# A change to a kernel

A Trainium2 kernel in raw Bass. Each change is traced through the code before it is run; then its result is given, and at the end why.

## The inputs

The reference program's inputs, by name, type and shape:

~~~text
L0_attn_x: float32 [2, 2048, 256]
L0_attn_Wq: float32 [256, 256]
L0_attn_Wk: float32 [256, 256]
L0_attn_Wv: float32 [256, 256]
L0_attn_Wu: float32 [256, 256]
L0_attn_Wo: float32 [256, 256]
L0_ffn_W_r: float32 [256, 256]
L0_ffn_W_k: float32 [256, 256]
L0_ffn_W_v: float32 [256, 256]
L0_ffn_mu_r: float32 [256]
L0_ffn_mu_k: float32 [256]
~~~

## The kernel

This version passes the check below. Parts that the changes do not touch are left out, as marked.

~~~python
from contextlib import ExitStack
import concourse.bass as bass
from concourse import mybir
F32 = mybir.dt.float32
F32R = mybir.dt.float32r
I32 = mybir.dt.int32
ALU = mybir.AluOpType
ACT = mybir.ActivationFunctionType
AX_X = mybir.AxisListType.X
P = 128
D = 256
HALVES = D // P
HEAD = 16
HEADS = D // HEAD
TILES = 4
BLOCK = TILES * P
ROW = TILES * D
BANK = 512
LN_EPS = 1e-5
NORM_EPS = 1e-12
RSQRT_MAGIC = 0x5F3759DF
NEWTON_STEPS = 3
FFN_W = ("ffn_k", "ffn_r", "ffn_v")
ATT_W = ("k", "u", "q")
FFN = [(1, b) for b in range(8)] + [(2, b) for b in range(8)]
def macaron(nc, x, w_t, mu_r, mu_k, out):
    tokens = x.shape[0]
    batches, seq = 2, tokens // 2
    NB = tokens // BLOCK
    BB = seq // BLOCK
    assert x.shape[1] == D and NB == 8 and BB == 4
    with ExitStack() as ctx:
        def sb(name, shape, dt=F32):
            return ctx.enter_context(nc.sbuf_tensor(name, shape, dt))
        def sem(name):
            return ctx.enter_context(nc.semaphore(name))
        xs = sb("xs", [P, NB * ROW])
        silu_u = sb("silu_u", [P, NB * ROW])
        q_store = sb("q_store", [P, NB, HALVES, BLOCK])
        raw_ffn = silu_u[:, 4 * ROW:4 * ROW + 2 * HALVES * D].rearrange("p (n c e) -> p n c e", n=2, c=HALVES)
        raw_att = silu_u[:, 6 * ROW:6 * ROW + 3 * HALVES * D].rearrange("p (n c e) -> p n c e", n=3, c=HALVES)
        wv = sb("wv", [P, HALVES, D])
        ffn_hi = sb("ffn_hi", [P, 3, HALVES, D], F32R)
        ffn_lo = sb("ffn_lo", [P, 3, HALVES, D], F32R)
# ... lines 45 to 48 left out
        mu = sb("mu", [P, 2, HALVES])
        one_mu = sb("one_mu", [P, 2, HALVES])
# ... lines 51 to 62 left out
        rstdA = sb("rstdA", [P, TILES])
        shiftA = sb("shiftA", [P, TILES])
        rstdB = sb("rstdB", [P, NB, TILES])
        rstd2B = sb("rstd2B", [P, NB, TILES])
        clampB = sb("clampB", [P, NB, TILES])
        xn = sb("xn", [P, TILES, D])
        halo = sb("halo", [P, 3, HALVES])
        mix = sb("mix", [P, 2, HALVES, BLOCK])
        mix_k_hi = sb("mix_k_hi", [P, HALVES, BLOCK], F32R)
        mix_k_lo = sb("mix_k_lo", [P, HALVES, BLOCK], F32R)
        mix_r_hi = sb("mix_r_hi", [P, HALVES, BLOCK], F32R)
        mix_r_lo = sb("mix_r_lo", [P, HALVES, BLOCK], F32R)
        act_k = sb("act_k", [P, HALVES, BLOCK])
        act_hi = sb("act_hi", [P, HALVES, BLOCK], F32R)
        act_lo = sb("act_lo", [P, HALVES, BLOCK], F32R)
# ... lines 78 to 92 left out
        psK = ctx.enter_context(nc.psum_tensor("psK", [P, 2, BANK], F32))
        psRV = ctx.enter_context(nc.psum_tensor("psRV", [P, 2, BANK], F32))
        psA = ctx.enter_context(nc.psum_tensor("psA", [P, 2, BANK], F32))
        psX = ctx.enter_context(nc.psum_tensor("psX", [P, 2, BANK], F32))
        s_x0 = [sem(f"s_x0_{t}") for t in range(TILES)]
        s_x_in = [sem(f"s_x_in_{b}") for b in range(NB)]
        s_w_in = {name: sem(f"s_w_in_{name}") for name in (*FFN_W, *ATT_W, "v", "o")}
        s_mu_in = sem("s_mu_in")
        s_const = sem("s_const")
        s_zero = sem("s_zero")
        s_one_mu = sem("s_one_mu")
        s_wmean = sem("s_wmean")
        s_wcen = sem("s_wcen")
        s_ffn_hi = sem("s_ffn_hi")
        s_ffn_lo = sem("s_ffn_lo")
        s_att_hi = sem("s_att_hi")
        s_att_lo = sem("s_att_lo")
        s_bnA = sem("s_bnA")
        s_aggA = sem("s_aggA")
        s_mvA = sem("s_mvA")
        s_lnA = sem("s_lnA")
        s_xn = sem("s_xn")
        s_xn0 = sem("s_xn0")
        s_tA = sem("s_tA")
        s_col0 = sem("s_col0")
        s_prev = sem("s_prev")
        s_mix = sem("s_mix")
        s_halo = sem("s_halo")
        s_hi_k = sem("s_hi_k")
        s_hi_r = sem("s_hi_r")
        s_lo_k = sem("s_lo_k")
        s_lo_r = sem("s_lo_r")
# ... lines 125 to 127 left out
        s_sq = sem("s_sq")
        s_act = sem("s_act")
        s_act_lo = sem("s_act_lo")
# ... lines 131 to 169 left out
        NEWTON_OPS = 3 + 3 * NEWTON_STEPS - 1
        LAST = len(FFN) - 1
        def row(tile, block, start=0, n=ROW):
            return tile[:, block * ROW + start:block * ROW + start + n]
        def tile_row(tile, block, t):
            return row(tile, block, t * D, D)
        def added(n):
            stage, b = FFN[n]
            return (s_x1 if stage == 1 else s_x3), 2 * (b + 1)
        def gate_of(n):
            if n > NB and n % 2:
                return k_tok[:].rearrange("p (g t) d -> p g (t d)", g=2)
            return gate[:]
        def by_head(ap):
            return ap.rearrange("p (g e) -> p g e", e=HEAD)
        def norm_half(engine, g):
            tiles = by_head(gout[:, 2 * g:2 * g + 2, :].rearrange("p t d -> p (t d)"))
            n = heads // 2
            return engine.tensor_tensor(
                tiles, tiles, head_rn[:, g * n:(g + 1) * n].unsqueeze(2).to_broadcast([P, n, HEAD]), ALU.mult)
        block = ctx.enter_context(nc.Block())
        def raw_of(i):
            return ffn_v_plain[:] if FFN_W[i] == "ffn_v" else raw_ffn[:, i, :, :]
        def weight_rows(name):
            return w_t[name].rearrange("(c p) e -> p c e", p=P)
        @block.sync
        def _(sp):
            def load_x(b):
                sp.dma_start(row(xs, b).rearrange("p (t d) -> p t d", t=TILES),
                             x[b * BLOCK:(b + 1) * BLOCK, :].rearrange("(t p) d -> p t d", p=P)
                             ).then_inc(s_x_in[b], 16)
            def store_x(b):
                sp.wait_ge(s_x3, 2 * (b + 1))
                sp.dma_start(out[b * BLOCK:(b + 1) * BLOCK, :].rearrange("(t p) d -> p t d", p=P),
                             row(xs, b).rearrange("p (t d) -> p t d", t=TILES)).then_inc(s_out, 16)
            for t in range(TILES):
                sp.dma_start(tile_row(xs, 0, t), x[t * P:(t + 1) * P, :]).then_inc(s_x0[t], 16)
            load_x(1)
            sp.dma_start(ffn_v_plain[:], weight_rows("ffn_v")).then_inc(s_w_in["ffn_v"], 16)
            for n, name in enumerate(ATT_W):
                sp.dma_start(raw_att[:, n, :, :], weight_rows(name)).then_inc(s_w_in[name], 16)
            sp.dma_start(wv[:], weight_rows("v")).then_inc(s_w_in["v"], 16)
            load_x(2)
            sp.dma_start(wo[:], weight_rows("o")).then_inc(s_w_in["o"], 16)
            for b in range(3, NB):
                load_x(b)
            for b in range(NB - 1):
                store_x(b)
            for t in range(TILES):
                sp.wait_ge(s_x3_last, t + 1)
                sp.dma_start(out[(NB - 1) * BLOCK + t * P:(NB - 1) * BLOCK + (t + 1) * P, :],
                             tile_row(xs, NB - 1, t)).then_inc(s_out, 16)
            sp.wait_ge(s_out, 16 * (NB - 1 + TILES))
        @block.gpsimd
        def _(pool):
            nc.gpsimd.memset(ident[:], 0.0).then_inc(s_const, 1)
            nc.gpsimd.memset(head_mask[:], 1.0 / HEAD).then_inc(s_const, 1)
            nc.gpsimd.memset(minus_half[:], -0.5).then_inc(s_const, 1)
            nc.gpsimd.memset(mean_w[:], 1.0 / D).then_inc(s_const, 1)
            pool.wait_ge(s_const, 4)
            nc.gpsimd.affine_select(out=ident[:], in_=ident[:], compare_op=ALU.not_equal, fill=1.0, base=0,
                                    pattern=[[-1, P]], channel_multiplier=1).then_inc(s_const, 1)
            mask = by_head(head_mask[:])
            nc.gpsimd.affine_select(out=mask, in_=mask, compare_op=ALU.is_ge, fill=0.0, base=0,
                                    pattern=[[-HEAD, P // HEAD], [0, HEAD]],
                                    channel_multiplier=1).then_inc(s_const, 1)
            pool.wait_ge(s_const, 6)
            nc.gpsimd.affine_select(out=mask, in_=mask, compare_op=ALU.is_ge, fill=0.0, base=HEAD - 1,
                                    pattern=[[HEAD, P // HEAD], [0, HEAD]],
                                    channel_multiplier=-1).then_inc(s_const, 1)
            def scales_a(n):
                pool.wait_ge(s_mvA, 2 * (n + 1))
                if n > 0:
                    pool.wait_ge(s_xn, 4 * n - 2)
                    pool.wait_ge(s_xn0, 2)
                nc.gpsimd.tensor_tensor(rstdA[:], var_epsA[:], minus_half[:], ALU.pow).then_inc(s_lnA, 1)
                pool.wait_ge(s_lnA, 2 * n + 1)
                nc.gpsimd.tensor_tensor(shiftA[:], neg_meanA[:], rstdA[:], ALU.mult).then_inc(s_lnA, 1)
            def scales_b(a):
                pool.wait_ge(s_mvB, 2 * (a + 1))
                nc.gpsimd.tensor_tensor(rstdB[:, a, :], var_epsB[:], minus_half[:], ALU.pow).then_inc(s_lnB, 1)
                pool.wait_ge(s_lnB, 2 * a + 1)
                nc.gpsimd.tensor_tensor(rstd2B[:, a, :], rstdB[:, a, :], rstdB[:, a, :],
                                        ALU.mult).then_inc(s_lnB, 1)
            def k_low(n):
                for h in range(HALVES):
                    pool.wait_ge(s_hi_k, 2 * n + h + 1)
                    nc.gpsimd.tensor_tensor(mix_k_lo[:, h, :], mix[:, 0, h, :], mix_k_hi[:, h, :].bitcast(F32),
                                            ALU.subtract).then_inc(s_lo_k, 1)
            def act_squares(n):
                for h in range(HALVES):
                    pool.wait_ge(s_act_hi, 2 * n + h + 1)
                    nc.gpsimd.tensor_tensor(act_k[:, h, :], act_k[:, h, :], act_k[:, h, :],
                                            ALU.mult).then_inc(s_sq, 1)
            def act_low(n, squares=True):
                if squares:
                    act_squares(n)
                for h in range(HALVES):
                    pool.wait_ge(s_sq, 2 * n + h + 1)
                    nc.gpsimd.tensor_tensor(act_lo[:, h, :], act_k[:, h, :], act_hi[:, h, :].bitcast(F32),
                                            ALU.subtract).then_inc(s_act_lo, 1)
            def weights_low(which):
                for i in which:
                    pool.wait_ge(s_att_hi, i + 1)
                    nc.gpsimd.tensor_tensor(att_lo[:, :, i, :], raw_att[:, i, :, :],
                                            att_hi[:, :, i, :].bitcast(F32),
                                            ALU.subtract).then_inc(s_att_lo, 1)
            def norm_second(j):
                pool.wait_ge(s_rn, j + 1)
                pool.wait_ge(s_gu, 2 * j + 2)
                norm_half(nc.gpsimd, 1).then_inc(s_gn1, 1)
            def add_ffn2(n):
                b = FFN[n][1]
                for g in range(2):
                    pool.wait_ge(s_gated, 2 * n + g + 1)
                    xb = row(xs, b, g * BANK, BANK)
                    nc.gpsimd.tensor_tensor(xb, xb, gate_of(n)[:, g, :], ALU.add).then_inc(s_x3, 1)
            scales_a(0)
            scales_a(1)
            k_low(0)
            weights_low((0, 1))
            act_low(0)
            k_low(1)
            scales_a(2)
            weights_low((2,))
            scales_b(0)
            for i in range(1, 5):
                act_low(i)
                k_low(i + 1)
                scales_a(i + 2)
                scales_b(i)
# ... lines 301 to 321 left out
                    if n + 2 <= LAST:
                        scales_a(n + 2)
                k_low(n + 1)
            add_ffn2(14)
        @block.scalar
        def _(act):
            act.dma_start(raw_ffn[:, 0, :, :], weight_rows("ffn_k")).then_inc(s_w_in["ffn_k"], 16)
            act.dma_start(mu[:, 0, :], mu_k).then_inc(s_mu_in, 16)
            act.dma_start(mu[:, 1, :], mu_r).then_inc(s_mu_in, 16)
            act.dma_start(raw_ffn[:, 1, :, :], weight_rows("ffn_r")).then_inc(s_w_in["ffn_r"], 16)
            def ffn_weight_high(i):
                act.wait_ge(s_w_in[FFN_W[i]], 16)
                nc.scalar.activation(ffn_hi[:, i, :, :], raw_of(i), ACT.Identity).then_inc(s_ffn_hi, 1)
            def att_weight_high(i):
                act.wait_ge(s_wcen, i + 1)
                nc.scalar.activation(att_hi[:, :, i, :], raw_att[:, i, :, :],
                                     ACT.Identity).then_inc(s_att_hi, 1)
            def normalize(n, tiles=range(TILES)):
                b = FFN[n][1]
                act.wait_ge(s_lnA, 2 * (n + 1))
                if n > 0:
                    act.wait_ge(s_tA, 2 * n)
                for t in tiles:
                    nc.scalar.activation(xn[:, t, :], tile_row(xs, b, t), ACT.Identity,
                                         bias=shiftA[:, t:t + 1], scale=rstdA[:, t:t + 1]).then_inc(s_xn, 1)
            def previous(n, halves=range(HALVES)):
                if n > 0:
                    act.wait_ge(s_lo_k, 2 * n)
                    act.wait_ge(s_lo_r, 2 * n)
                else:
                    act.wait_ge(s_one_mu, 1)
                for h in halves:
                    act.wait_ge(s_tA, 2 * n + h + 1)
                    for rk in range(2):
                        nc.scalar.activation(mix[:, rk, h, 1:BLOCK], psA[:, h, 0:BLOCK - 1], ACT.Copy,
                                             scale=one_mu[:, rk, h:h + 1]).then_inc(s_prev, 1)
            def mix_high(n, rk):
                hi, done, used = ((mix_k_hi, s_hi_k, s_k), (mix_r_hi, s_hi_r, s_r))[rk]
                if n > 0:
                    act.wait_ge(used, 2 * n)
                for h in range(HALVES):
                    act.wait_ge(s_mix, 4 * n + 2 * h + rk + 1)
                    nc.scalar.activation(hi[:, h, :], mix[:, rk, h, :], ACT.Identity).then_inc(done, 1)
            def activate_k(n):
                for h in range(HALVES):
                    act.wait_ge(s_k, 2 * n + h + 1)
                    if n > 0 and h == 0:
                        act.wait_ge(s_act_lo, 2 * n)
                    nc.scalar.activation(act_k[:, h, :], psK[:, h, :], ACT.Relu).then_inc(s_relu, 1)
                    if n > 0 and h == 0:
                        act.wait_ge(s_v, 2 * n)
                    act.wait_ge(s_relu, 2 * n + h + 1)
                    nc.scalar.activation(act_hi[:, h, :], act_k[:, h, :], ACT.Square).then_inc(s_act_hi, 1)
            def activate_k2(n):
                for h in range(HALVES):
                    act.wait_ge(s_k, 2 * n + h + 1)
                    if h == 0:
                        act.wait_ge(s_v, 2 * n)
                        act.wait_ge(s_act_lo, 2 * NB)
                    nc.scalar.activation(act_k[:, h, :], psK[:, h, :], ACT.Relu).then_inc(s_relu, 1)
                    act.wait_ge(s_relu, 2 * n + h + 1)
                    nc.scalar.activation(act_k[:, h, :], act_k[:, h, :], ACT.Square).then_inc(s_act, 1)
            def sigmoid_r(n, g):
                act.wait_ge(s_r, 2 * n + g + 1)
                if n > 0 and g == 0 and n != NB + 1:
                    act.wait_ge(*added(n - 2 if n > NB else n - 1))
                nc.scalar.activation(gate_of(n)[:, g, :], psRV[:, g, :], ACT.Sigmoid).then_inc(s_gate, 1)
            def x2_high(a):
                for h in range(HALVES):
                    act.wait_ge(s_tB, 2 * a + h + 1)
                    if a > 0 and h == 0:
                        act.wait_ge(s_q, 2 * a)
                    nc.scalar.activation(x2_hi[:, h, :], psX[:, h, :], ACT.Identity).then_inc(s_x2hi, 1)
            def sigmoid_u(a, t):
                act.wait_ge(s_kt, 4 * a + t + 1)
                if t == 0:
                    act.wait_ge(s_lnB, 2 * a + 1)
                    if a == 4:
                        act.wait_ge(s_att_lo, 3)
                        act.wait_ge(s_ffn_lo, 3)
                nc.scalar.activation(tile_row(silu_u, a, t), (psX, psK)[t // 2][:, t % 2, D:2 * D], ACT.Sigmoid,
                                     scale=rstdB[:, a, t:t + 1]).then_inc(s_sig, 1)
            def relu_q(a):
                for m in range(HALVES):
                    act.wait_ge(s_q, 2 * a + m + 1)
                    nc.scalar.activation(q_store[:, a, m, :], psX[:, m, :], ACT.Relu).then_inc(s_relu_q, 1)
            def square_heads(j):
                ps = psA if j < BB else psK
                for g in range(2):
                    act.wait_ge(s_o, 2 * j + g + 1)
                    if j > 0 and g == 0:
                        act.wait_ge(s_ss, 2 * j)
                    nc.scalar.activation(squares[:, g, :], ps[:, g, :], ACT.Square,
                                         scale=float(HEAD) ** -0.5).then_inc(s_squares, 1)
            def keep_g_rows(j):
                for h in range(HALVES):
                    act.wait_ge(s_tg, 2 * j + h + 1)
                    if j > 0 and h == 0:
                        act.wait_ge(s_wo, 2 * j)
                    nc.scalar.activation(g_t[:, h, :], psX[:, h, :], ACT.Identity).then_inc(s_g, 1)
            act.wait_ge(s_zero, 1)
            nc.scalar.activation(warm[:], warm[:], ACT.Sigmoid)
            ffn_weight_high(0)
            ffn_weight_high(1)
            normalize(0, tiles=(0, 1))
            previous(0)
            mix_high(0, 0)
            mix_high(0, 1)
            normalize(1)
            ffn_weight_high(2)
            att_weight_high(0)
            att_weight_high(1)
            activate_k(0)
            previous(1)
            sigmoid_r(0, 0)
            sigmoid_r(0, 1)
            mix_high(1, 0)
            mix_high(1, 1)
            normalize(2)
            att_weight_high(2)
            def front(i, nxt, a):
                activate_k(i)
                if a is not None:
                    x2_high(a)
                if nxt is not None:
                    previous(nxt)
                sigmoid_r(i, 0)
                if nxt is not None:
                    mix_high(nxt, 0)
# ... lines 451 to 514 left out
        def _(dve):
            nc.vector.memset(warm[:], 0.0).then_inc(s_zero, 1)
            nc.vector.memset(halo[:], 0.0).then_inc(s_halo, 1)
            def ffn_weight_low(i):
                dve.wait_ge(s_ffn_hi, i + 1)
                nc.vector.tensor_tensor(ffn_lo[:, i, :, :], raw_of(i), ffn_hi[:, i, :, :].bitcast(F32),
                                        ALU.subtract).then_inc(s_ffn_lo, 1)
            def center_weights(bank):
                for i, w in enumerate(((raw_att[:, 0], raw_att[:, 1]), (raw_att[:, 2], wv[:]))[bank]):
                    dve.wait_ge(s_wmean, bank + 1)
                    mean = psX[:, bank, i * D:(i + 1) * D]
                    nc.vector.tensor_tensor(w, w, mean.unsqueeze(1).to_broadcast([P, HALVES, D]),
                                            ALU.subtract).then_inc(s_wcen, 1)
            def stats_a(n):
                stage, b = FFN[n]
                if stage == 2:
                    dve.wait_ge(s_x2, 2 * (b + 1))
                elif b > 0:
                    dve.wait_ge(s_x_in[b], 16)
                if n > 0:
                    dve.wait_ge(s_mvA, 2 * n)
                for t in range(TILES):
                    if n == 0:
                        dve.wait_ge(s_x0[t], 16)
                    nc.vector.bn_stats(statsA[:, t, :], tile_row(xs, b, t)).then_inc(s_bnA, 1)
                for t in range(TILES):
                    dve.wait_ge(s_bnA, 4 * n + t + 1)
                    nc.vector.bn_aggr(meanvarA[:, t, :], statsA[:, t, :]).then_inc(s_aggA, 1)
                if n > 0:
                    dve.wait_ge(s_lnA, 2 * n)
                dve.wait_ge(s_aggA, 4 * (n + 1))
                nc.vector.tensor_scalar(var_epsA[:], meanvarA[:, :, 1], LN_EPS, None, ALU.add).then_inc(s_mvA, 1)
                nc.vector.tensor_scalar(neg_meanA[:], meanvarA[:, :, 0], -1.0, None, ALU.mult).then_inc(s_mvA, 1)
            def stats_b(a):
                dve.wait_ge(s_x1, 2 * (a + 1))
                if a > 0:
                    dve.wait_ge(s_mvB, 2 * a)
                for t in range(TILES):
                    nc.vector.bn_stats(statsB[:, t, :], tile_row(xs, a, t)).then_inc(s_bnB, 1)
                for t in range(TILES):
                    dve.wait_ge(s_bnB, 4 * a + t + 1)
                    nc.vector.bn_aggr(meanvarB[:, t, :], statsB[:, t, :]).then_inc(s_aggB, 1)
                if a > 0:
                    dve.wait_ge(s_lnB, 2 * a)
                dve.wait_ge(s_aggB, 4 * (a + 1))
                nc.vector.tensor_scalar(var_epsB[:], meanvarB[:, :, 1], LN_EPS, None, ALU.add).then_inc(s_mvB, 1)
                nc.vector.tensor_scalar(clampB[:, a, :], meanvarB[:, :, 1], LN_EPS, NORM_EPS ** 2,
                                        ALU.add, ALU.mult).then_inc(s_mvB, 1)
            def first_column(n):
                stage, b = FFN[n]
                which = 0 if b % BB == 0 else stage
                if n > 0:
                    dve.wait_ge(s_lo_k, 2 * n)
                    dve.wait_ge(s_lo_r, 2 * n)
                else:
                    dve.wait_ge(s_one_mu, 1)
                dve.wait_ge(s_halo, n + 1)
                nc.vector.tensor_tensor(mix[:, :, :, 0], one_mu[:],
                                        halo[:, which, :].unsqueeze(1).to_broadcast([P, 2, HALVES]),
                                        ALU.mult).then_inc(s_col0, 1)
            def mix_current(n, halves=range(HALVES)):
                stage, b = FFN[n]
                dve.wait_ge(s_col0, n + 1)
                for h in halves:
                    dve.wait_ge(s_prev, 4 * n + 2 * h + 2)
                    for rk in range(2):
                        m = mix[:, rk, h, :]
                        nc.vector.scalar_tensor_tensor(out=m, in0=psA[:, h, :], scalar=mu[:, rk, h:h + 1], in1=m,
                                                       op0=ALU.mult, op1=ALU.add).then_inc(s_mix, 1)
                if HALVES - 1 in halves:
                    nc.vector.tensor_copy(halo[:, stage, :], psA[:, :, BLOCK - 1]).then_inc(s_halo, 1)
            def r_low(n):
                for h in range(HALVES):
                    dve.wait_ge(s_hi_r, 2 * n + h + 1)
                    nc.vector.tensor_tensor(mix_r_lo[:, h, :], mix[:, 1, h, :], mix_r_hi[:, h, :].bitcast(F32),
                                            ALU.subtract).then_inc(s_lo_r, 1)
            def gate_ffn(n, g):
                dve.wait_ge(s_v, 2 * n + g + 1)
                nc.vector.scalar_tensor_tensor(out=gate_of(n)[:, g, :], in0=psRV[:, g, :], scalar=0.5, in1=gate_of(n)[:, g, :],
                                               op0=ALU.mult, op1=ALU.mult).then_inc(s_gated, 1)
            def add_ffn1(n, g):
                b = FFN[n][1]
                dve.wait_ge(s_gated, 2 * n + g + 1)
                xb = row(xs, b, g * BANK, BANK)
                nc.vector.tensor_tensor(xb, xb, gate_of(n)[:, g, :], ALU.add).then_inc(s_x1, 1)
            def x2_low(a):
                for h in range(HALVES):
                    dve.wait_ge(s_x2hi, 2 * a + h + 1)
                    nc.vector.tensor_tensor(x2_lo[:, h, :], psX[:, h, :], x2_hi[:, h, :].bitcast(F32),
                                            ALU.subtract).then_inc(s_x2lo, 1)
            def keep_k(a, t):
                dve.wait_ge(s_ku, 4 * a + t + 1)
                if t == 0:
                    dve.wait_ge(s_lnB, 2 * (a + 1))
                    if a > 0:
                        dve.wait_ge(s_gt, a)
                nc.vector.tensor_scalar(k_tok[:, t, :], (psX, psK)[t // 2][:, t % 2, 0:D], 0.0,
                                        rstd2B[:, a, t:t + 1], ALU.max, ALU.mult).then_inc(s_kt, 1)
            def silu(a, t):
                dve.wait_ge(s_sig, 4 * a + t + 1)
                su = tile_row(silu_u, a, t)
                nc.vector.scalar_tensor_tensor(out=su, in0=(psX, psK)[t // 2][:, t % 2, D:2 * D],
                                               scalar=rstdB[:, a, t:t + 1], in1=su, op0=ALU.mult,
                                               op1=ALU.mult).then_inc(s_silu, 1)
            def keep_g(a):
                dve.wait_ge(s_gt, a + 1)
                ps = psK[:, 0, :].rearrange("p (c e) -> p c e", c=HALVES)
                if a % BB == 0:
                    if a > 0:
                        dve.wait_ge(s_kv, a // BB)
                    nc.vector.tensor_copy(g_acc[:], ps).then_inc(s_gacc, 1)
                else:
                    dve.wait_ge(s_gacc, a)
                    nc.vector.tensor_tensor(g_acc[:], g_acc[:], ps, ALU.add).then_inc(s_gacc, 1)
            def mask_kv(batch):
                dve.wait_ge(s_kv, batch + 1)
                nc.vector.tensor_tensor(kv_bd[:, batch, :, :],
                                        (psA, psRV)[batch][:, 1, 0:D].rearrange("p (h e) -> p h e", h=HALVES),
                                        head_mask[:].unsqueeze(1).to_broadcast([P, HALVES, P]),
                                        ALU.mult).then_inc(s_kvbd, 1)
            def gate_heads(j):
                ps = psA if j < BB else psK
                for g in range(2):
                    dve.wait_ge(s_squares, 2 * j + g + 1)
                    if j > 0 and g == 0:
                        dve.wait_ge(s_tg, 2 * j)
                    nc.vector.tensor_tensor(gout[:, 2 * g:2 * g + 2, :].rearrange("p t d -> p (t d)"), ps[:, g, :],
                                            row(silu_u, j, g * BANK, BANK), ALU.mult).then_inc(s_gu, 1)
            def head_norms(j):
                n = heads // 2
                for g in range(2):
                    nc.vector.tensor_reduce(head_ss[:, g * n:(g + 1) * n], by_head(squares[:, g, :]),
                                            AX_X, ALU.add).then_inc(s_ss, 1)
                dve.wait_ge(s_ss, 2 * (j + 1))
                step = [0]
                def then(ins):
                    step[0] += 1
                    ins.then_inc(s_newton, 1)
                    dve.wait_ge(s_newton, j * NEWTON_OPS + step[0])
                ss = head_ss[:].rearrange("p (t h) -> p t h", t=TILES)
                then(nc.vector.tensor_tensor(ss, ss, clampB[:, j, :].unsqueeze(2).to_broadcast([P, TILES, HEADS]),
                                             ALU.max))
                then(nc.vector.tensor_scalar(head_half, head_ss[:].bitcast(I32), 1, None, ALU.arith_shift_right))
                then(nc.vector.tensor_scalar(head_y[:].bitcast(I32), head_half, -1.0, float(RSQRT_MAGIC),
                                             ALU.mult, ALU.add))
                if j > 0:
                    dve.wait_ge(s_gn1, j)
                for i in range(NEWTON_STEPS):
                    last = i == NEWTON_STEPS - 1
                    then(nc.vector.tensor_tensor(head_t[:], head_y[:], head_y[:], ALU.mult))
                    then(nc.vector.scalar_tensor_tensor(out=head_t[:], in0=head_t[:], scalar=-0.5, in1=head_ss[:],
                                                        op0=ALU.mult, op1=ALU.mult))
                    y = nc.vector.scalar_tensor_tensor(out=head_rn[:] if last else head_y[:], in0=head_t[:],
                                                       scalar=1.5, in1=head_y[:], op0=ALU.add, op1=ALU.mult)
                    if last:
                        y.then_inc(s_rn, 1)
                    else:
                        then(y)
                assert step[0] == NEWTON_OPS
                dve.wait_ge(s_rn, j + 1)
                norm_half(nc.vector, 0).then_inc(s_gn0, 1)
            def add_attention(j):
                for g in range(2):
                    dve.wait_ge(s_wo, 2 * j + g + 1)
                    xb = row(xs, j, g * BANK, BANK)
                    nc.vector.tensor_tensor(xb, xb, psX[:, g, :], ALU.add).then_inc(s_x2, 1)
            def finish_last():
                for t in range(TILES):
# ... lines 683 to 685 left out
                    nc.vector.scalar_tensor_tensor(out=gated, in0=(psRV, psX)[t % 2][:, t // 2, 0:D], scalar=0.5,
                                                   in1=gated, op0=ALU.mult, op1=ALU.mult).then_inc(s_gated_last, 1)
                    dve.wait_ge(s_gated_last, t + 1)
                    xb = tile_row(xs, NB - 1, t)
                    nc.vector.tensor_tensor(xb, xb, gated, ALU.add).then_inc(s_x3_last, 1)
            stats_a(0)
            ffn_weight_low(0)
            ffn_weight_low(1)
            dve.wait_ge(s_lnA, 2)
            for t in (2, 3):
                nc.vector.tensor_scalar(xn[:, t, :], tile_row(xs, 0, t), rstdA[:, t:t + 1], shiftA[:, t:t + 1],
                                        ALU.mult, ALU.add).then_inc(s_xn0, 1)
            dve.wait_ge(s_mu_in, 32)
            nc.vector.tensor_scalar(one_mu[:], mu[:], -1.0, 1.0, ALU.mult, ALU.add).then_inc(s_one_mu, 1)
            first_column(0)
            stats_a(1)
            mix_current(0)
            center_weights(0)
            r_low(0)
            ffn_weight_low(2)
            center_weights(1)
            first_column(1)
            mix_current(1)
            stats_a(2)
            gate_ffn(0, 0)
            add_ffn1(0, 0)
            gate_ffn(0, 1)
            add_ffn1(0, 1)
            r_low(1)
            stats_b(0)
            def projections(a, mixed):
                for t in range(TILES):
                    keep_k(a, t)
                    if t > 0:
                        silu(a, t - 1)
                    if t == 2 and mixed is not None:
                        r_low(mixed)
                silu(a, TILES - 1)
            for i in range(1, 7):
                if 1 < i <= 5:
                    stats_a(i + 2)
                x2_low(i - 1)
                first_column(i + 1)
                mix_current(i + 1)
                if i == 1:
                    stats_a(3)
                projections(i - 1, i + 1)
                gate_ffn(i, 0)
                add_ffn1(i, 0)
                gate_ffn(i, 1)
                add_ffn1(i, 1)
                stats_b(i)
# ... lines 738 to 752 left out
            add_attention(1)
            gate_heads(2)
            head_norms(2)
            x2_low(7)
            keep_g(6)
            stats_a(9)
            first_column(8)
            mix_current(8)
            projections(7, 8)
            gate_heads(3)
            add_attention(2)
            keep_g(7)
            stats_a(10)
            mask_kv(1)
            for n in range(8, 13):
                j = n - 5
                if n > 8:
                    gate_ffn(n - 1, 0)
                    gate_ffn(n - 1, 1)
                head_norms(j)
                if n > 8:
                    stats_a(n + 2)
                first_column(n + 1)
                mix_current(n + 1, (0,))
                mix_current(n + 1, (1,))
                if j + 1 < NB:
                    gate_heads(j + 1)
                    add_attention(j)
                r_low(n + 1)
            for n in range(13, LAST):
                gate_ffn(n - 1, 0)
                gate_ffn(n - 1, 1)
                if n == 13:
                    add_attention(NB - 1)
                    stats_a(LAST)
                first_column(n + 1)
                mix_current(n + 1)
                r_low(n + 1)
            gate_ffn(14, 0)
            gate_ffn(14, 1)
            finish_last()
        @block.tensor
        def _(pe):
            def product(dst, a_hi, a_lo, b_hi, b_lo, start, stop):
                nc.tensor.matmul(dst, a_hi, b_hi, start=start, stop=False)
                nc.tensor.matmul(dst, a_hi, b_lo, start=False, stop=False)
                return nc.tensor.matmul(dst, a_lo, b_hi, start=False, stop=stop)
            def tok(t):
                return slice(t * P, (t + 1) * P)
            def transpose_a(n, free=()):
                if n > 0:
                    pe.wait_ge(s_halo, n + 1)
                for s, v in free:
                    pe.wait_ge(s, v)
                for h in range(HALVES):
                    for t in range(TILES):
                        if h == 0 and n == 0 and t >= 2:
                            pe.wait_ge(s_xn0, t - 1)
                        elif h == 0:
                            pe.wait_ge(s_xn, t + 1 if n == 0 else 4 * n - 2 + t + 1)
                        last = nc.tensor.transpose(psA[:, h, tok(t)], xn[:, t, h * P:(h + 1) * P], ident[:])
                    last.then_inc(s_tA, 1)
            def ffn_k(n, free=()):
                for s, v in free:
                    pe.wait_ge(s, v)
                for m in range(HALVES):
                    for c in range(HALVES):
                        if m == 0:
                            pe.wait_ge(s_hi_k, 2 * n + c + 1)
                            pe.wait_ge(s_lo_k, 2 * n + c + 1)
                        last = product(psK[:, m, :], ffn_hi[:, 0, c, tok(m)], ffn_lo[:, 0, c, tok(m)],
                                       mix_k_hi[:, c, :], mix_k_lo[:, c, :], c == 0, c == HALVES - 1)
                    last.then_inc(s_k, 1)
            def ffn_r(n):
                pe.wait_ge(s_hi_r, 2 * n + 2)
                pe.wait_ge(s_lo_r, 2 * n + 2)
                if n > 0:
                    pe.wait_ge(s_gated, 2 * n)
                for t in range(TILES):
                    for c in range(HALVES):
                        last = product(psRV[:, t // 2, (t % 2) * D:(t % 2 + 1) * D], mix_r_hi[:, c, tok(t)],
                                       mix_r_lo[:, c, tok(t)], ffn_hi[:, 1, c, :], ffn_lo[:, 1, c, :],
                                       c == 0, c == HALVES - 1)
                    if t % 2:
                        last.then_inc(s_r, 1)
            def ffn_v(n):
                pe.wait_ge(s_act_lo, 2 * n + 2)
                for t in range(TILES):
                    if t % 2 == 0:
                        pe.wait_ge(s_gate, 2 * n + t // 2 + 1)
                    for c in range(HALVES):
                        last = product(psRV[:, t // 2, (t % 2) * D:(t % 2 + 1) * D], act_hi[:, c, tok(t)],
                                       act_lo[:, c, tok(t)], ffn_hi[:, 2, c, :], ffn_lo[:, 2, c, :],
                                       c == 0, c == HALVES - 1)
                    if t % 2:
                        last.then_inc(s_v, 1)
# ... lines 849 to 886 left out
            def gram(a):
                pe.wait_ge(s_kt, 4 * a + 4)
                pe.wait_ge(s_silu, 4 * a + 4)
                for f in range(HALVES):
                    for t in range(TILES):
                        last = nc.tensor.matmul(psK[:, 0, f * D:(f + 1) * D], row(xs, a, t * D + f * P, P),
                                                k_tok[:, t, :], start=(t == 0), stop=(t == TILES - 1))
                last.then_inc(s_gt, 1)
# ... lines 895 to 903 left out
            def q_of(a, free):
                for s, v in free:
                    pe.wait_ge(s, v)
                for m in range(HALVES):
                    for c in range(HALVES):
                        last = product(psX[:, m, :], att_hi[:, c, 2, tok(m)], att_lo[:, c, 2, tok(m)],
                                       x2_hi[:, c, :], x2_lo[:, c, :], c == 0, c == HALVES - 1)
                    last.then_inc(s_q, 1)
# ... lines 912 to 934 left out
            def project_out(j):
                pe.wait_ge(s_g, 2 * j + 2)
                pe.wait_ge(s_w_in["o"], 16)
                for t in range(TILES):
                    for c in range(HALVES):
                        last = nc.tensor.matmul(psX[:, t // 2, (t % 2) * D:(t % 2 + 1) * D], g_t[:, c, tok(t)],
                                                wo[:, c, :], start=(c == 0), stop=(c == HALVES - 1))
                    if t % 2:
                        last.then_inc(s_wo, 1)
            def weight_means(bank):
                names = (("k", "u"), ("q", "v"))[bank]
                for name in names:
                    pe.wait_ge(s_w_in[name], 16)
                for n in range(2):
                    w = wv[:] if names[n] == "v" else raw_att[:, 2 * bank + n]
                    for c in range(HALVES):
                        last = nc.tensor.matmul(psX[:, bank, n * D:(n + 1) * D], mean_w[:], w[:, c, :],
                                                start=(c == 0), stop=(c == HALVES - 1))
                last.then_inc(s_wmean, 1)
            def keep_clock_up(n):
                for _ in range(n):
                    nc.tensor.transpose(psRV[:, 0, 0:P], ident[:], ident[:])
            pe.wait_ge(s_const, 7)
            keep_clock_up(40)
            transpose_a(0)
            keep_clock_up(10)
            weight_means(0)
            pe.wait_ge(s_ffn_lo, 1)
            ffn_k(0)
            weight_means(1)
            transpose_a(1)
            pe.wait_ge(s_ffn_lo, 2)
            ffn_r(0)
            pe.wait_ge(s_ffn_lo, 3)
            ffn_v(0)
            ffn_k(1, [(s_relu, 2)])
            transpose_a(2)
            pe.wait_ge(s_wcen, 4)
            transpose_b(0)
            ffn_r(1)
# ... lines 975 to 1053 left out
_W = {"ffn_k": "L0_ffn_W_k", "ffn_r": "L0_ffn_W_r", "ffn_v": "L0_ffn_W_v", "k": "L0_attn_Wk",
      "v": "L0_attn_Wv", "u": "L0_attn_Wu", "q": "L0_attn_Wq", "o": "L0_attn_Wo"}
def kernel(**inputs):
# ... lines 1057 to 1066 left out
    def dram(name):
        return nc.dram_tensor(name, arrays[name].shape, F32, kind="ExternalInput").ap()
    out = nc.dram_tensor("out_dram", arrays["x_dram"].shape, F32, kind="ExternalOutput").ap()
# ... lines 1070 to 1074 left out
~~~

## The check

Each version is built for the chip and then run in the instruction-level simulator with its race detector on. The run must end, and the outputs must be finite and agree with the reference within bounds. A version can fail by a data race, a semaphore race, a deadlock, NaN or inf, wrong values, a read of memory that it has not written, or a refusal by the build. The simulator fills memory that was never written with NaN and refuses most reads of bytes that still belong to an earlier tile.

## Change 1, to the kernel above

~~~diff
--- before.py
+++ after.py
@@ -66,7 +66,7 @@
         rstd2B = sb("rstd2B", [P, NB, TILES])
         clampB = sb("clampB", [P, NB, TILES])
         xn = sb("xn", [P, TILES, D])
-        halo = sb("halo", [P, 3, HALVES])
+        halo = sb("halo", [P, 3, 2, HALVES])
         mix = sb("mix", [P, 2, HALVES, BLOCK])
         mix_k_hi = sb("mix_k_hi", [P, HALVES, BLOCK], F32R)
         mix_k_lo = sb("mix_k_lo", [P, HALVES, BLOCK], F32R)
@@ -104,7 +104,7 @@
         s_wmean = sem("s_wmean")
         s_wcen = sem("s_wcen")
         s_ffn_hi = sem("s_ffn_hi")
-        s_ffn_lo = sem("s_ffn_lo")
+        s_ffn_lo = [sem(f"s_ffn_lo_{name}") for name in FFN_W]
         s_att_hi = sem("s_att_hi")
         s_att_lo = sem("s_att_lo")
         s_bnA = sem("s_bnA")
@@ -114,7 +114,6 @@
         s_xn = sem("s_xn")
         s_xn0 = sem("s_xn0")
         s_tA = sem("s_tA")
-        s_col0 = sem("s_col0")
         s_prev = sem("s_prev")
         s_mix = sem("s_mix")
         s_halo = sem("s_halo")
@@ -176,6 +175,10 @@
         def added(n):
             stage, b = FFN[n]
             return (s_x1 if stage == 1 else s_x3), 2 * (b + 1)
+        def mix_part(n, rk, h):
+            return 4 * n + (2 * rk + h if n == 0 else 2 * h + rk) + 1
+        def prev_part(n, rk, h):
+            return mix_part(n, rk, h) + n + 1
         def gate_of(n):
             if n > NB and n % 2:
                 return k_tok[:].rearrange("p (g t) d -> p g (t d)", g=2)
@@ -202,9 +205,11 @@
                 sp.wait_ge(s_x3, 2 * (b + 1))
                 sp.dma_start(out[b * BLOCK:(b + 1) * BLOCK, :].rearrange("(t p) d -> p t d", p=P),
                              row(xs, b).rearrange("p (t d) -> p t d", t=TILES)).then_inc(s_out, 16)
-            for t in range(TILES):
+            for t in (0, 1):
                 sp.dma_start(tile_row(xs, 0, t), x[t * P:(t + 1) * P, :]).then_inc(s_x0[t], 16)
+            sp.dma_start(raw_ffn[:, 0, :, :], weight_rows("ffn_k")).then_inc(s_w_in["ffn_k"], 16)
             load_x(1)
+            sp.dma_start(raw_ffn[:, 1, :, :], weight_rows("ffn_r")).then_inc(s_w_in["ffn_r"], 16)
             sp.dma_start(ffn_v_plain[:], weight_rows("ffn_v")).then_inc(s_w_in["ffn_v"], 16)
             for n, name in enumerate(ATT_W):
                 sp.dma_start(raw_att[:, n, :, :], weight_rows(name)).then_inc(s_w_in[name], 16)
@@ -285,13 +290,18 @@
                     xb = row(xs, b, g * BANK, BANK)
                     nc.gpsimd.tensor_tensor(xb, xb, gate_of(n)[:, g, :], ALU.add).then_inc(s_x3, 1)
             scales_a(0)
+            pool.wait_ge(s_ffn_hi, 1)
+            nc.gpsimd.tensor_tensor(ffn_lo[:, 0, :, :], raw_of(0), ffn_hi[:, 0, :, :].bitcast(F32),
+                                    ALU.subtract).then_inc(s_ffn_lo[0], 1)
             scales_a(1)
-            k_low(0)
-            weights_low((0, 1))
-            act_low(0)
+            for h in range(HALVES):
+                pool.wait_ge(s_hi_r, h + 1)
+                nc.gpsimd.tensor_tensor(mix_r_lo[:, h, :], mix[:, 1, h, :], mix_r_hi[:, h, :].bitcast(F32),
+                                        ALU.subtract).then_inc(s_lo_r, 1)
+            act_squares(0)
+            scales_a(2)
             k_low(1)
-            scales_a(2)
-            weights_low((2,))
+            weights_low((0, 1, 2))
             scales_b(0)
             for i in range(1, 5):
                 act_low(i)
@@ -325,10 +335,10 @@
             add_ffn2(14)
         @block.scalar
         def _(act):
-            act.dma_start(raw_ffn[:, 0, :, :], weight_rows("ffn_k")).then_inc(s_w_in["ffn_k"], 16)
+            for t in (2, 3):
+                act.dma_start(tile_row(xs, 0, t), x[t * P:(t + 1) * P, :]).then_inc(s_x0[t], 16)
             act.dma_start(mu[:, 0, :], mu_k).then_inc(s_mu_in, 16)
             act.dma_start(mu[:, 1, :], mu_r).then_inc(s_mu_in, 16)
-            act.dma_start(raw_ffn[:, 1, :, :], weight_rows("ffn_r")).then_inc(s_w_in["ffn_r"], 16)
             def ffn_weight_high(i):
                 act.wait_ge(s_w_in[FFN_W[i]], 16)
                 nc.scalar.activation(ffn_hi[:, i, :, :], raw_of(i), ACT.Identity).then_inc(s_ffn_hi, 1)
@@ -344,23 +354,29 @@
                 for t in tiles:
                     nc.scalar.activation(xn[:, t, :], tile_row(xs, b, t), ACT.Identity,
                                          bias=shiftA[:, t:t + 1], scale=rstdA[:, t:t + 1]).then_inc(s_xn, 1)
+            def first_column(n):
+                stage, b = FFN[n]
+                act.wait_ge(s_halo, n + 1)
+                nc.scalar.activation(mix[:, :, :, 0], halo[:, 0 if b % BB == 0 else stage, :, :],
+                                     ACT.Copy).then_inc(s_prev, 1)
+            def previous_part(n, rk, h):
+                act.wait_ge(s_tA, 2 * n + h + 1)
+                nc.scalar.activation(mix[:, rk, h, 1:BLOCK], psA[:, h, 0:BLOCK - 1], ACT.Copy,
+                                     scale=one_mu[:, rk, h:h + 1]).then_inc(s_prev, 1)
             def previous(n, halves=range(HALVES)):
-                if n > 0:
-                    act.wait_ge(s_lo_k, 2 * n)
-                    act.wait_ge(s_lo_r, 2 * n)
-                else:
-                    act.wait_ge(s_one_mu, 1)
+                act.wait_ge(s_lo_k, 2 * n)
+                act.wait_ge(s_lo_r, 2 * n)
+                if 0 in halves:
+                    first_column(n)
                 for h in halves:
-                    act.wait_ge(s_tA, 2 * n + h + 1)
                     for rk in range(2):
-                        nc.scalar.activation(mix[:, rk, h, 1:BLOCK], psA[:, h, 0:BLOCK - 1], ACT.Copy,
-                                             scale=one_mu[:, rk, h:h + 1]).then_inc(s_prev, 1)
-            def mix_high(n, rk):
+                        previous_part(n, rk, h)
+            def mix_high(n, rk, halves=range(HALVES)):
                 hi, done, used = ((mix_k_hi, s_hi_k, s_k), (mix_r_hi, s_hi_r, s_r))[rk]
                 if n > 0:
                     act.wait_ge(used, 2 * n)
-                for h in range(HALVES):
-                    act.wait_ge(s_mix, 4 * n + 2 * h + rk + 1)
+                for h in halves:
+                    act.wait_ge(s_mix, mix_part(n, rk, h))
                     nc.scalar.activation(hi[:, h, :], mix[:, rk, h, :], ACT.Identity).then_inc(done, 1)
             def activate_k(n):
                 for h in range(HALVES):
@@ -398,7 +414,8 @@
                     act.wait_ge(s_lnB, 2 * a + 1)
                     if a == 4:
                         act.wait_ge(s_att_lo, 3)
-                        act.wait_ge(s_ffn_lo, 3)
+                        for done in s_ffn_lo:
+                            act.wait_ge(done, 1)
                 nc.scalar.activation(tile_row(silu_u, a, t), (psX, psK)[t // 2][:, t % 2, D:2 * D], ACT.Sigmoid,
                                      scale=rstdB[:, a, t:t + 1]).then_inc(s_sig, 1)
             def relu_q(a):
@@ -422,21 +439,26 @@
             act.wait_ge(s_zero, 1)
             nc.scalar.activation(warm[:], warm[:], ACT.Sigmoid)
             ffn_weight_high(0)
+            normalize(0, tiles=(0, 1))
             ffn_weight_high(1)
-            normalize(0, tiles=(0, 1))
-            previous(0)
-            mix_high(0, 0)
+            first_column(0)
+            act.wait_ge(s_one_mu, 1)
+            for h in range(HALVES):
+                previous_part(0, 0, h)
+            for h in range(HALVES):
+                mix_high(0, 0, (h,))
+                previous_part(0, 1, h)
             mix_high(0, 1)
+            activate_k(0)
             normalize(1)
             ffn_weight_high(2)
             att_weight_high(0)
-            att_weight_high(1)
-            activate_k(0)
             previous(1)
             sigmoid_r(0, 0)
             sigmoid_r(0, 1)
             mix_high(1, 0)
             mix_high(1, 1)
+            att_weight_high(1)
             normalize(2)
             att_weight_high(2)
             def front(i, nxt, a):
@@ -518,7 +540,7 @@
             def ffn_weight_low(i):
                 dve.wait_ge(s_ffn_hi, i + 1)
                 nc.vector.tensor_tensor(ffn_lo[:, i, :, :], raw_of(i), ffn_hi[:, i, :, :].bitcast(F32),
-                                        ALU.subtract).then_inc(s_ffn_lo, 1)
+                                        ALU.subtract).then_inc(s_ffn_lo[i], 1)
             def center_weights(bank):
                 for i, w in enumerate(((raw_att[:, 0], raw_att[:, 1]), (raw_att[:, 2], wv[:]))[bank]):
                     dve.wait_ge(s_wmean, bank + 1)
@@ -560,29 +582,21 @@
                 nc.vector.tensor_scalar(var_epsB[:], meanvarB[:, :, 1], LN_EPS, None, ALU.add).then_inc(s_mvB, 1)
                 nc.vector.tensor_scalar(clampB[:, a, :], meanvarB[:, :, 1], LN_EPS, NORM_EPS ** 2,
                                         ALU.add, ALU.mult).then_inc(s_mvB, 1)
-            def first_column(n):
-                stage, b = FFN[n]
-                which = 0 if b % BB == 0 else stage
-                if n > 0:
-                    dve.wait_ge(s_lo_k, 2 * n)
-                    dve.wait_ge(s_lo_r, 2 * n)
-                else:
-                    dve.wait_ge(s_one_mu, 1)
-                dve.wait_ge(s_halo, n + 1)
-                nc.vector.tensor_tensor(mix[:, :, :, 0], one_mu[:],
-                                        halo[:, which, :].unsqueeze(1).to_broadcast([P, 2, HALVES]),
-                                        ALU.mult).then_inc(s_col0, 1)
+            def mix_one(n, rk, h):
+                dve.wait_ge(s_prev, prev_part(n, rk if n == 0 else 1, h))
+                m = mix[:, rk, h, :]
+                nc.vector.scalar_tensor_tensor(out=m, in0=psA[:, h, :], scalar=mu[:, rk, h:h + 1], in1=m,
+                                               op0=ALU.mult, op1=ALU.add).then_inc(s_mix, 1)
+            def next_column(n):
+                nc.vector.tensor_tensor(halo[:, FFN[n][0], :, :], one_mu[:],
+                                        psA[:, :, BLOCK - 1].unsqueeze(1).to_broadcast([P, 2, HALVES]),
+                                        ALU.mult).then_inc(s_halo, 1)
             def mix_current(n, halves=range(HALVES)):
-                stage, b = FFN[n]
-                dve.wait_ge(s_col0, n + 1)
                 for h in halves:
-                    dve.wait_ge(s_prev, 4 * n + 2 * h + 2)
                     for rk in range(2):
-                        m = mix[:, rk, h, :]
-                        nc.vector.scalar_tensor_tensor(out=m, in0=psA[:, h, :], scalar=mu[:, rk, h:h + 1], in1=m,
-                                                       op0=ALU.mult, op1=ALU.add).then_inc(s_mix, 1)
+                        mix_one(n, rk, h)
                 if HALVES - 1 in halves:
-                    nc.vector.tensor_copy(halo[:, stage, :], psA[:, :, BLOCK - 1]).then_inc(s_halo, 1)
+                    next_column(n)
             def r_low(n):
                 for h in range(HALVES):
                     dve.wait_ge(s_hi_r, 2 * n + h + 1)
@@ -689,29 +703,37 @@
                     xb = tile_row(xs, NB - 1, t)
                     nc.vector.tensor_tensor(xb, xb, gated, ALU.add).then_inc(s_x3_last, 1)
             stats_a(0)
-            ffn_weight_low(0)
-            ffn_weight_low(1)
             dve.wait_ge(s_lnA, 2)
             for t in (2, 3):
                 nc.vector.tensor_scalar(xn[:, t, :], tile_row(xs, 0, t), rstdA[:, t:t + 1], shiftA[:, t:t + 1],
                                         ALU.mult, ALU.add).then_inc(s_xn0, 1)
             dve.wait_ge(s_mu_in, 32)
             nc.vector.tensor_scalar(one_mu[:], mu[:], -1.0, 1.0, ALU.mult, ALU.add).then_inc(s_one_mu, 1)
-            first_column(0)
             stats_a(1)
-            mix_current(0)
+            for h in range(HALVES):
+                mix_one(0, 0, h)
+            for h in range(HALVES):
+                dve.wait_ge(s_hi_k, h + 1)
+                nc.vector.tensor_tensor(mix_k_lo[:, h, :], mix[:, 0, h, :], mix_k_hi[:, h, :].bitcast(F32),
+                                        ALU.subtract).then_inc(s_lo_k, 1)
+            for h in range(HALVES):
+                mix_one(0, 1, h)
+            next_column(0)
+            ffn_weight_low(1)
+            stats_a(2)
             center_weights(0)
-            r_low(0)
+            for h in range(HALVES):
+                dve.wait_ge(s_sq, h + 1)
+                nc.vector.tensor_tensor(act_lo[:, h, :], act_k[:, h, :], act_hi[:, h, :].bitcast(F32),
+                                        ALU.subtract).then_inc(s_act_lo, 1)
             ffn_weight_low(2)
             center_weights(1)
-            first_column(1)
             mix_current(1)
-            stats_a(2)
+            r_low(1)
             gate_ffn(0, 0)
             add_ffn1(0, 0)
             gate_ffn(0, 1)
             add_ffn1(0, 1)
-            r_low(1)
             stats_b(0)
             def projections(a, mixed):
                 for t in range(TILES):
@@ -725,10 +747,9 @@
                 if 1 < i <= 5:
                     stats_a(i + 2)
                 x2_low(i - 1)
-                first_column(i + 1)
+                if i == 1:
+                    stats_a(i + 2)
                 mix_current(i + 1)
-                if i == 1:
-                    stats_a(3)
                 projections(i - 1, i + 1)
                 gate_ffn(i, 0)
                 add_ffn1(i, 0)
@@ -756,7 +777,6 @@
             x2_low(7)
             keep_g(6)
             stats_a(9)
-            first_column(8)
             mix_current(8)
             projections(7, 8)
             gate_heads(3)
@@ -772,7 +792,6 @@
                 head_norms(j)
                 if n > 8:
                     stats_a(n + 2)
-                first_column(n + 1)
                 mix_current(n + 1, (0,))
                 mix_current(n + 1, (1,))
                 if j + 1 < NB:
@@ -785,7 +804,6 @@
                 if n == 13:
                     add_attention(NB - 1)
                     stats_a(LAST)
-                first_column(n + 1)
                 mix_current(n + 1)
                 r_low(n + 1)
             gate_ffn(14, 0)
@@ -957,15 +975,15 @@
             pe.wait_ge(s_const, 7)
             keep_clock_up(40)
             transpose_a(0)
-            keep_clock_up(10)
+            keep_clock_up(20)
+            pe.wait_ge(s_ffn_lo[0], 1)
+            ffn_k(0)
             weight_means(0)
-            pe.wait_ge(s_ffn_lo, 1)
-            ffn_k(0)
             weight_means(1)
             transpose_a(1)
-            pe.wait_ge(s_ffn_lo, 2)
+            pe.wait_ge(s_ffn_lo[1], 1)
             ffn_r(0)
-            pe.wait_ge(s_ffn_lo, 3)
+            pe.wait_ge(s_ffn_lo[2], 1)
             ffn_v(0)
             ffn_k(1, [(s_relu, 2)])
             transpose_a(2)
~~~

### Trace

1. The hunks in order.
- `halo` grows from `[P,3,2]` to `[P,3,2,2]`, 24 to 48 bytes per partition. `s_ffn_lo` becomes three semaphores and `s_col0` goes.
- `mix_part` and `prev_part` compute the `s_mix` and `s_prev` values.
- SP and ACT trade loads: ACT takes x tiles 2 and 3, SP takes ffn_k and ffn_r.
- Pool takes `ffn_lo[:,0]` and `mix_r_lo` for n=0, and only squares act 0. DVE takes `mix_k_lo` and `act_lo` for n=0.
- ACT writes column 0 of `mix`, and its n=0 order is by part. `activate_k(0)` moves ahead of `normalize(1)`, and `att_weight_high(1)` moves later.
- DVE loses `first_column` and gains `mix_one` and `next_column`. `stats_a(2)`, `stats_a(3)` and `r_low(1)` move.
- PE runs `ffn_k(0)` before both `weight_means` and waits on the split `s_ffn_lo`.

2. `s_prev` numbers. For n=0 ACT increments: column 1, (0,0) 2, (0,1) 3, (rk1,h0) 4, (rk1,h1) 5. `prev_part(0,rk,h)` is 2rk+h+2, giving 2, 3, 4, 5. For n=1, column 6, then 7, 8, 9, 10; DVE waits with rk=1 for 5+2h+3 = 8 and 10. For n=15, the base is 75, the column 76, h0 ends at 78 and h1 at 80; the formula gives 78 and 80. A split call `previous(n,(1,))` adds no column because of `if 0 in halves`. The counts agree.

3. `s_mix` numbers. DVE at n=0 does (k,h0), (k,h1), (r,h0), (r,h1), values 1 to 4. `mix_part(0,rk,h)` = 2rk+h+1 matches. For n>0 it is 4n+2h+rk+1, which equals the old wait and the loop order h outer, rk inner.

4. Do ACT and DVE meet in one psA bank at n=0? The Trainium skill's PSUM page counts read against read in one bank and quadrant as a collision. After `s_prev` 2, DVE reads bank 0 while ACT may read bank 1. ACT returns to bank 0 for (rk1,h0) only after `mix_high(0,0,(0,))` waits `s_mix >= 1`, so the DVE read there has ended. It returns to bank 1 only after `s_mix >= 2`. DVE's (r,h0) waits for 4 and may run beside ACT's (rk1,h1) in bank 1, which is a different bank. (r,h1) waits for 5. For n>0, rk is forced to 1 in the wait, so both ACT reads of the bank are done. `next_column` reads both banks after the h1 waits, when ACT has finished with them. PE refills psA only on `s_halo >= n+1`. No overlap.

5. `one_mu` lost DVE's wait on `s_one_mu`, and `next_column(0)` reads it on DVE. The skill's VectorE page says DRAIN does not protect a same-engine read after write. Is there a path? ACT does `act.wait_ge(s_one_mu, 1)` before (0,0), whose increment makes `s_prev` 2, and DVE waits for 2 in `mix_one(0,0,0)`. That closes it. The memset of `halo` reaches `next_column(0)` the same way: ACT's column waits `s_halo >= 1`, then increments `s_prev`.

6. `halo` contents. `first_column(1)` reads `halo[:,1]` on `s_halo >= 2`, written by `next_column(0)`. n=4 and n=8 read slot 0, which stays zero. n=9 reads slot 2 on `s_halo >= 10`, after `next_column(8)`. Overwriting slot `stage` at n follows `s_prev` of n, hence ACT's read. The value is still one_mu times the last column, now multiplied before storing. Shapes are `[P,2,2]` on every side; `next_column` has one PSUM and one SBUF input on DVE, which is legal.

7. Column 0 and the rest of `mix` are disjoint writes on ACT. Before n=1, `previous` waits `s_lo_k >= 2` and `s_lo_r >= 2`, which cover the DVE and Pool readers and, through `s_hi_k` and `s_hi_r`, ACT's own. DVE's dropped waits on those are inherited through `s_prev`.

8. Can semaphores with two incrementing engines race?
- `s_lo_k`: DVE gives 1, 2. Pool's `k_low(1)` waits `s_hi_k >= 3`, from `mix_high(1,0)`, after ACT waited `s_lo_k >= 2`.
- `s_lo_r`: Pool gives 1, 2. DVE's `r_low(1)` waits `s_hi_r >= 3`, after ACT waited `s_lo_r >= 2`.
- `s_act_lo`: DVE gives 1, 2. Pool's `act_low(1)` waits `s_act_hi >= 3`, after `activate_k(1)` waited `s_act_lo >= 2`.
- ffn_lo: Pool and DVE use separate semaphores, which is why the split is needed.
All are ordered.

9. Buffers crossing engines. `mix_k_lo` is rewritten by Pool after `s_hi_k` 3, itself behind `act.wait_ge(used, 2)` on `s_k`, so PE has read it. `mix_r_lo` has the same shield through `s_r`. `act_lo` is rewritten behind `s_v >= 2` in `activate_k(1)`. DVE's `act_lo` waits `s_sq`, which follows `s_act_hi`; both inputs are ready.

10. Deadlock run. `stats_a(0)` gives `s_mvA` 2, Pool gives `s_lnA` 2, ACT and DVE fill `xn`, and PE transposes to `s_tA` 2. `stats_a(1)` needs `s_x_in[1]` and `s_lnA` 2, both met. The mix chain reaches `s_lo_k` 2. Pool's `ffn_lo` needs `s_ffn_hi` 1, and `scales_a(1)` needs `s_mvA` 4, `s_xn` 2, `s_xn0` 2. PE passes `ffn_k(0)`.

11. Next, `stats_a(2)` needs `s_lnA` 4: met. `center_weights(0)` needs `s_wmean` 1, which follows `ffn_k(0)`. ACT's `activate_k(0)` feeds Pool's squares, which feed DVE's `act_lo`. `normalize(1)` needs `s_lnA` 4 and brings `s_xn` to 6. Pool's `scales_a(2)` needs `s_mvA` 6 and `s_xn` 6: met. `att_weight_high(0)` needs `s_wcen` 1. `transpose_a(1)` needs `s_halo` 2 and `s_xn` 6, then `previous(1)` goes.

12. DVE's `r_low(1)` now precedes `gate_ffn(0,0)`. It needs `mix_high(1,1)`, behind `sigmoid_r(0,1)`, behind `ffn_r(0)`, which needs only `s_hi_r`, `s_lo_r` 2 and `s_ffn_lo[1]`. None depends on gate 0. `ffn_v(0)` has `s_act_lo` 2 and `s_ffn_lo[2]`. `normalize(2)` has `s_lnA` 6, and `s_tA` 4. `stats_a(3)` at i=1 needs `s_lnA` 6, already given. No cycle.

13. Weight space: raw_ffn lies in block 4 of `silu_u`. `sigmoid_u(4,0)` waits for all three `s_ffn_lo`, covering Pool and DVE readers. Each x tile still has its own `s_x0[t]`, and DVE waits on all four. `transpose_b`, `k_and_u` and later schedules are partly left out and are not judged.

14. The riskiest new access is ACT's second pass over psA at n=0 beside DVE's reads; `act.wait_ge(s_mix, mix_part(n, rk, h))` separates them. Same-engine use of `one_mu` closes through `s_prev`. No fault follows from the printed lines, so a pass is forecast.

Verdict before the run: it passes the check (chance of passing: 90 in 100).

### Result

The version passed the check.

## Why change 1 passed

A near version failed with a semaphore race:

~~~text
SemaphoreRace: DVE (I-1390) increments semaphore 127:s_ffn_lo from 1 to 2 and is not ordered after PE (I-2763)'s wait for it >= 1, which can be met by Pool (I-110) (incremented it to 1) and also by this update: on hardware the wait may pass after either.
~~~

From that version to this one (the hunks that bear on the fault; 14 others are left out):

~~~diff
--- before.py
+++ after.py
@@ -105,5 +105,5 @@
         s_wcen = sem("s_wcen")
         s_ffn_hi = sem("s_ffn_hi")
-        s_ffn_lo = sem("s_ffn_lo")
+        s_ffn_lo = [sem(f"s_ffn_lo_{name}") for name in FFN_W]
         s_att_hi = sem("s_att_hi")
         s_att_lo = sem("s_att_lo")
@@ -292,5 +293,5 @@
             pool.wait_ge(s_ffn_hi, 1)
             nc.gpsimd.tensor_tensor(ffn_lo[:, 0, :, :], raw_of(0), ffn_hi[:, 0, :, :].bitcast(F32),
-                                    ALU.subtract).then_inc(s_ffn_lo, 1)
+                                    ALU.subtract).then_inc(s_ffn_lo[0], 1)
             scales_a(1)
             for h in range(HALVES):
@@ -407,5 +415,6 @@
                     if a == 4:
                         act.wait_ge(s_att_lo, 3)
-                        act.wait_ge(s_ffn_lo, 3)
+                        for done in s_ffn_lo:
+                            act.wait_ge(done, 1)
                 nc.scalar.activation(tile_row(silu_u, a, t), (psX, psK)[t // 2][:, t % 2, D:2 * D], ACT.Sigmoid,
                                      scale=rstdB[:, a, t:t + 1]).then_inc(s_sig, 1)
@@ -531,5 +541,5 @@
                 dve.wait_ge(s_ffn_hi, i + 1)
                 nc.vector.tensor_tensor(ffn_lo[:, i, :, :], raw_of(i), ffn_hi[:, i, :, :].bitcast(F32),
-                                        ALU.subtract).then_inc(s_ffn_lo, 1)
+                                        ALU.subtract).then_inc(s_ffn_lo[i], 1)
             def center_weights(bank):
                 for i, w in enumerate(((raw_att[:, 0], raw_att[:, 1]), (raw_att[:, 2], wv[:]))[bank]):
@@ -983,12 +977,12 @@
             transpose_a(0)
             keep_clock_up(20)
-            pe.wait_ge(s_ffn_lo, 1)
+            pe.wait_ge(s_ffn_lo[0], 1)
             ffn_k(0)
             weight_means(0)
             weight_means(1)
             transpose_a(1)
-            pe.wait_ge(s_ffn_lo, 2)
+            pe.wait_ge(s_ffn_lo[1], 1)
             ffn_r(0)
-            pe.wait_ge(s_ffn_lo, 3)
+            pe.wait_ge(s_ffn_lo[2], 1)
             ffn_v(0)
             ffn_k(1, [(s_relu, 2)])
~~~

The easiest break was the split of `ffn_lo` between engines. Pool now writes `ffn_lo[:, 0]` once `s_ffn_hi` is 1, while DVE writes parts 1 and 2. The near version counted all three on one `s_ffn_lo`. DVE's `ffn_weight_low(1)` waits only for `s_ffn_hi` 2, and nothing on DVE before it waits for Pool's subtract. Either increment could therefore meet `pe.wait_ge(s_ffn_lo, 1)`, and `ffn_k(0)` could start on an unwritten part 0.

The message names the race: the increment from 1 to 2 on DVE is not ordered after PE's wait for `>= 1`, which Pool or DVE may satisfy. It is not ordered after Pool's increment either, which would also have made it safe. I-1390 is likely `ffn_weight_low(1)`, and I-2763 likely the wait before `ffn_k(0)`.

Here `s_ffn_lo = [sem(f"s_ffn_lo_{name}") for name in FFN_W]` gives each part one producer and one increment. PE waits on `[0]`, `[1]` and `[2]` for 1 each, and `sigmoid_u` waits on all three. The kernel before the change was protected by making all three increments on DVE, in order.

The shared `s_lo_k`, `s_lo_r` and `s_act_lo` stay sound because the second engine increments only after both of the first engine's increments: ACT waits for each of them at 2 before it brings `s_hi_k`, `s_hi_r` and `s_act_hi` to 3. PE has also used n=0's data by then, since `s_k`, `s_r` and `s_v` at 2 gate the same increments.

On a chip. No chip run of this version is shown, and a pass in the simulator leaves that open.

The trace in hindsight. The forecast was right. Step 8 decided it: "Pool and DVE use separate semaphores, which is why the split is needed". It did not say which wait a shared count would spoil; the near run shows PE's wait for 1. For the other shared semaphores step 8 orders the increments, which is enough for the PE waiters too; the `s_k`, `s_r` and `s_v` gates of step 9 protect the buffers. Recounted: `s_prev` is 2 to 5 at n=0, 8 and 10 at n=1, 78 and 80 at n=15; `s_halo` is 10 after `next_column(8)`. The pass settles, in the simulator only, the `one_mu` doubt of step 5, the psA bank doubt of step 4 and the reordered start of steps 10 to 12. Step 13 left the omitted schedules unjudged.

To carry over. When one of several producers that share a counting semaphore moves to another engine, check for each low wait that every later increment from the other engine is ordered after the wait or after the increments that it counts. If neither holds, the wait does not prove which data is ready.
